# A change to a kernel

A Trainium2 kernel in raw Bass. Each change is traced through the code before it is run; then its result is given, and at the end why.

## The inputs

From the reference program:

~~~python
kernel_name = 'mk_gnn_ffn_d1_gnn_r8_4c6cfe'
~~~

The reference program's inputs, by name, type and shape:

~~~text
x: float32 [384, 1024]
src: int32 [6144]
dst: int32 [6144]
edge_type_5: int32 [6144]
L0_gnn_edge_type_weights: float32 [4]
L0_gnn_wq: float32 [1024, 1024]
L0_gnn_bq: float32 [1024]
L0_gnn_wk: float32 [1024, 1024]
L0_gnn_bk: float32 [1024]
L0_gnn_wv: float32 [1024, 1024]
L0_gnn_bv: float32 [1024]
L0_gnn_wiq: float32 [1024, 1024]
L0_gnn_biq: float32 [1024]
L0_gnn_wik: float32 [1024, 1024]
L0_gnn_bik: float32 [1024]
L0_gnn_wiv: float32 [1024, 1024]
L0_gnn_biv: float32 [1024]
L0_gnn_wo: float32 [1024, 1024]
L0_gnn_bo: float32 [1024]
L0_ffn_clip_x: float32 [1]
L0_ffn_clip_down: float32 [1]
L0_ffn_w_gate: float32 [352, 1024]
L0_ffn_w_up: float32 [352, 1024]
L0_ffn_w_down: float32 [1024, 352]
~~~

## The kernel

This version passes the check below. Parts that the changes do not touch are left out, as marked.

~~~python
from contextlib import ExitStack
import concourse.bass as bass
from concourse import mybir
P = 128
ALU = mybir.AluOpType
ACT = mybir.ActivationFunctionType
AX = mybir.AxisListType
F32 = mybir.dt.float32
F32R = mybir.dt.float32r
BF16 = mybir.dt.bfloat16
F16 = mybir.dt.float16
# ... lines 12 to 18 stand in the diff
EPS = 1e-5
# ... lines 20 to 26 stand in the diff
    HALF = F // 2
    D = F // HEADS
    EC = edge_cols.shape[2]
    SPAN = P // 2
    IT = w_gate_up.shape[0] // 2
    I = w_down.shape[2]
# ... lines 33 to 41 stand in the diff
        def sem(name):
            return ctx.enter_context(nc.semaphore(name))
        bank = [ctx.enter_context(nc.psum_tensor(f"bank{b}", [P, 512], F32)) for b in range(8)]
        rows = sb("rows", [P, NT, F], F32)
        raw = [sb(f"raw{r}", [P, F], F32) for r in range(RING)]
        w_hi = [sb(f"w_hi{r}", [P, F], F32R) for r in range(RING)]
        w_lo = [sb(f"w_lo{r}", [P, F], F32R) for r in range(RING)]
# ... lines 49 to 55 stand in the diff
        ones = sb("ones", [P, P], F32)
        bias = sb("bias", [P, 6, KT], F32)
        bo_all = sb("bo_all", [P, F], F32)
        stats = sb("stats", [P, NT, 2, 6], F32)
        mean_var = sb("mean_var", [P, NT, 2], F32)
        newton = sb("newton", [P, 6, NT], F32)
        neg_max = sb("neg_max", [P, 2, NT], F32)
        row_sum = sb("row_sum", [P, 2, NT], F32)
        row_inv = sb("row_inv", [P, 2, NT], F32)
        type_w = sb("type_w", [P, 5, 4], F32)
# ... lines 66 to 68 left out
        q_inv = sb("q_inv", [P, 4], F32)
        extremes = sb("extremes", [P, NT, 2, 2], F32)
        top = sb("top", [P, 24], F32)
        act_scale = sb("act_scale", [P, 2, IT], F32)
        with ExitStack() as early:
            key_parts = sb("key_parts", [P, 2, 192], I32, early)
            keys = sb("keys", [P, 192], F32, early)
            same = sb("same", [P, SPAN // KT, P - 1], BF16, early)
# ... lines 77 to 89 stand in the diff
            gate_s = sb("gate_s", [P, IT, N], F32, late)
# ... lines 91 to 94 left out
        k2_hi = sb("k2_hi", [P, KT, N], F32R)
# ... lines 96 to 105 left out
        with ExitStack() as early:
            normed = sb("normed", [P, NT, F], F32, early)
        yT_hi = sb("yT_hi", [P, KT, N], F32R)
        yT_lo = sb("yT_lo", [P, KT, N], F32R)
        with ExitStack() as early:
            picked = [sb(f"picked{b}", [P, NT, N], F32, early) for b in range(2)]
            ffn_raw = sb("ffn_raw", [P, 2 * F], F32, early)
            ffn_int = sb("ffn_int", [P, 2 * F], BF16, early)
        probs = [sb(f"probs{b}", [P, NT, N], F32) for b in range(2)]
# ... lines 115 to 118 left out
        edges_landed = sem("edges_landed")
        bo_landed = sem("bo_landed")
# ... lines 121 to 146 stand in the diff
        hi_split = sem("hi_split")
        lo_split = sem("lo_split")
        unit_done = sem("unit_done")
        y_hi_ready = sem("y_hi_ready")
# ... lines 151 to 154 left out
        ffn_ready = sem("ffn_ready")
# ... lines 156 to 158 left out
        scores_done = sem("scores_done")
        scored = sem("scored")
        exp_ready = sem("exp_ready")
        inv_ready = sem("inv_ready")
        probs_ready = sem("probs_ready")
        probs_turned = sem("probs_turned")
# ... lines 165 to 169 left out
        residual_ready = sem("residual_ready")
# ... lines 171 to 188 left out
        ffn_out_ready = sem("ffn_out_ready")
# ... lines 190 to 204 stand in the diff
        @block.sync
        def _(sp):
            for m in range(NT):
                sp.dma_start(rows[:, m, :], x.rearrange("(m p) f -> p m f", p=P)[:, m, :]).then_inc(x_landed[m], 16)
            for r in range(RING):
                sp.dma_start(raw[r][:], weights[r]).then_inc(w_landed[r], 16)
            sp.dma_start(edge_i[:], edge_cols.rearrange("a p c -> p a c")).then_inc(edges_landed, 16)
            sp.wait_ge(keys_cleared, 1)
            for a in range(2):
                sp.dma_start(key_parts[0:EC, a, 0:P], edge_rows[a]).then_inc(edges_landed, 16)
                sp.dma_start(key_parts[64:64 + EC, a, 0:SPAN], edge_rows[a][:, SPAN:P]).then_inc(edges_landed, 16)
            with sp.Fori(1, UNITS // RING) as g:
                for r in range(RING):
                    sp.wait_ge(hi_split, g * RING + (r + 1 - RING))
# ... lines 219 to 221 left out
            for m in range(NT):
                for h in range(2):
                    s = slice(h * HALF, (h + 1) * HALF)
                    sp.wait_ge((out_first, out_second)[h], m + 1)
                    sp.dma_start(out.rearrange("(m p) f -> p m f", p=P)[:, m, s], rows[:, m, s]).then_inc(stored, 16)
            sp.wait_ge(stored, 16 * NT * 2)
        @block.gpsimd
        def _(pool):
            steps = [0]
            def step(ins):
                ins.then_inc(pool_step, 1)
                steps[0] += 1
                pool.wait_ge(pool_step, steps[0])
            step(pool.memset(ones[:], 1.0))
            step(pool.affine_select(out=ident[:], in_=ones[:], compare_op=ALU.is_equal, fill=0.0, base=0,
                                    pattern=[[-1, P]], channel_multiplier=1))
            pool.tensor_copy(ident_b[:], ident[:]).then_inc(ident_ready, 1)
            pool.memset(key_parts[:], -1).then_inc(keys_cleared, 1)
# ... lines 240 to 273 stand in the diff
                    pool.wait_ge(ffn_rounded, j)
                if kind == "gate_up":
                    for g in range(2):
                        pool.dma_start(ffn_raw[:, g * F:(g + 1) * F], w_gate_up[2 * t + g]).then_inc(ffn_landed, 16)
                else:
                    for g in range(2):
                        pool.dma_start(ffn_raw[:, 2 * g * I:(2 * g + 2) * I].rearrange("p (t i) -> p t i", t=2),
                                       w_down[4 * t + 2 * g:4 * t + 2 * g + 2].rearrange("t p i -> p t i")) \
                            .then_inc(ffn_landed, 16)
            def ffn_integers(j):
                width, tiles = (F, 2) if FFN_JOBS[j][0] == "gate_up" else (I, 4)
                pool.wait_ge(ffn_scaled, j + 1)
                for g in range(tiles):
                    s = slice(g * width, (g + 1) * width)
                    step(pool.tensor_scalar(ffn_raw[:, s], ffn_raw[:, s], q_inv[:, g:g + 1], ROUND, ALU.mult, ALU.add))
                if j:
                    pool.wait_ge(ffn_turned, j)
# ... lines 291 to 315 stand in the diff
                                   ALU.mult, ALU.mult).then_inc(diagonals_ready, 1)
            for n in range(2 * NT):
                at = piece(n)
                pool.wait_ge(x_clipped, n + 1)
                pool.tensor_scalar(xqT[at], turned[at], -ROUND, 1.0, ALU.add, ALU.mult).then_inc(xq_ready, 1)
            for m in range(NT):
                pool.wait_ge(ffn_out_ready, m + 1)
                pool.tensor_tensor(rows[:, m, 0:HALF], rows[:, m, 0:HALF], ffn_out[:, m, 0:HALF], ALU.add) \
                    .then_inc(out_first, 1)
        @block.tensor
        def _(pe):
            def three(out_ap, a_hi, a_lo, b_hi, b_lo, first, last):
                pe.matmul(out_ap, a_hi, b_hi, start=first, stop=False)
                pe.matmul(out_ap, a_hi, b_lo, start=False, stop=False)
# ... lines 330 to 347 stand in the diff
                    pe.wait_ge(xT_ready, 2 * NT)
                with pe.Fori(0, GROUPS) as g:
                    for r in range(RING):
                        u = unit(p, g, r)
                        pe.wait_ge(lo_split, u + 1)
                        pe.wait_ge(y_ready, u + 1)
                        for k in range(KT):
                            if p % 2 and r == 0 and k > KT - RING:
                                pe.wait_ge(y_ready, (p - 1) * KT + k + 1 + RING)
                            s = slice(k * P, (k + 1) * P)
# ... lines 358 to 378 stand in the diff
                                              ffn_int[:, g * F + k * P:g * F + (k + 1) * P], ident_b[:])
                else:
                    for it in range(IT):
                        into = bank[4 if it < 2 else 7][:].bitcast(BF16)
                        w = min(P, I - it * P)
                        for q in range(4):
                            c = (4 * (it % 2) + q) * P
                            mm = pe.transpose(into[0:w, c:c + P], ffn_int[:, q * I + it * P:q * I + it * P + w],
                                              ident_b[:])
                mm.then_inc(ffn_turned, 1)
            def scores(h):
                a, c = slice(h % 2 * D, (h % 2 + 1) * D), h // 2
                for m in range(NT):
                    if h:
                        pe.wait_ge(scored, NT * (h - 1) + m + 1)
# ... lines 394 to 396 left out
                    three(bank[m][:, 0:N], q2_hi[a, c, n], q2_lo[a, c, n], k2_hi[a, c, :], k2_lo[a, c, :],
                          True, True).then_inc(scores_done, 1)
            project(0)
            pe.wait_ge(compared, 2 * KT + 1)
# ... lines 401 to 422 stand in the diff
                    for b in range(2):
# ... lines 424 to 427 left out
                        for m in range(NT):
# ... lines 429 to 431 left out
                            mm = three(bank[V2_BANKS[h][m]][:], yT_hi[:, k, n], yT_lo[:, k, n],
                                       w_hi[r][:, s], w_lo[r][:, s], k == 0, k == KT - 1)
# ... lines 434 to 440 stand in the diff
            def turn_probs(h):
                if h:
                    pe.wait_ge(pT_ready, NT * h)
                else:
                    pe.wait_ge(v2_ready, 2 * NT)
                    pe.wait_ge(ffn_ready, 10)
                for m in range(NT):
                    pe.wait_ge(probs_ready, NT * h + m + 1)
                    for c in range(NT):
                        mm = pe.transpose(bank[3 + c][:, m * P:(m + 1) * P], probs[h % 2][:, m, c * P:(c + 1) * P],
                                          ident[:])
                mm.then_inc(probs_turned, 1)
            def values(h):
                first = h // 2 * 2 * D
# ... lines 455 to 543 left out
        def _(act):
            def head(p, g, r):
                n = (r + AHEAD) % RING
                groups = g + (p * GROUPS + (r + AHEAD) // RING)
                act.wait_ge(w_landed[n], groups * 16 + 16)
                act.wait_ge(unit_done, unit(p, g, r) + (AHEAD + 1))
                act.activation(w_hi[n][:], raw[n][:], ACT.Copy).then_inc(hi_split, 1)
            def head_of_first(u):
                act.wait_ge(w_landed[u], 16)
                act.activation(w_hi[u][:], raw[u][:], ACT.Copy).then_inc(hi_split, 1)
            def root(n, m):
                act.wait_ge(var_ready, NT * n + m + 1)
                act.activation(newton[:, 1, m:m + 1], newton[:, 2, m:m + 1], ACT.Sqrt).then_inc(root_ready, 1)
            def normalise(m):
                act.wait_ge(std_ready, m + 1)
                act.activation(normed[:, m, :], rows[:, m, :], ACT.Identity, bias=newton[:, 5, m:m + 1],
                               scale=newton[:, 0, m:m + 1]).then_inc(norm_ready, 1)
            root(0, 0)
            normalise(0)
            root(0, 1)
# ... lines 564 to 576 stand in the diff
            act.wait_ge(act_step, 1)
            act.activation(type_w[:, 2, :], type_w[:, 1, :], ACT.Exp, scale=-1.0).then_inc(act_step, 1)
            act.wait_ge(act_step, 2)
            act.activation(type_w[:, 3, :], type_w[:, 2, :], ACT.Ln, bias=1.0).then_inc(softplus_exp, 1)
            def project(p):
                dst = (yT_hi, q2_hi, yT_hi, k2_hi, yT_hi)[p]
                with act.Fori(0, GROUPS) as g:
                    for r in range(RING):
                        head(p, g, r)
                        act.wait_ge(unit_done, unit(p, g, r) + (1 + RING))
                        act.activation(dst[:, bass.ds(g * RING + r, 1), :].rearrange("p a n -> p (a n)"),
                                       bank[r][:, 0:N], ACT.Identity,
                                       bias=bias[:, p, bass.ds(g * RING + r, 1)]).then_inc(y_hi_ready, 1)
            def take_ffn(j):
                kind, t = FFN_JOBS[j]
                act.wait_ge(ffn_turned, j + 1)
                into = bank[4][:].bitcast(BF16)
                if kind == "gate_up":
                    ins = act.activation(gate_upT[:, :, 0, t * P:(t + 1) * P], into.rearrange("p (k i) -> p k i", k=KT),
                                         ACT.Copy)
                else:
                    ins = act.activation(downT[:, 0:2, 4 * t * P:4 * (t + 1) * P],
                                         into.rearrange("p (t f) -> p t f", t=2), ACT.Copy)
                ins.then_inc(ffn_ready, 1)
            def exponentials(h, tiles):
                b = h % 2
                for m in tiles:
                    act.wait_ge(scored, NT * h + m + 1)
                    act.activation(probs[b][:, m, :], probs[b][:, m, :], ACT.Exp, bias=neg_max[:, b, m:m + 1],
# ... lines 606 to 618 stand in the diff
                for m in range(NT):
                    if m < NT - 1:
                        act.wait_ge(v2_done, 2 * h + m + 1)
                    else:
# ... lines 623 to 628 stand in the diff
            def probs_head(h):
                act.wait_ge(probs_turned, h + 1)
# ... lines 631 to 636 left out
                               bias=bias[a, 5, h // 2:h // 2 + 1]).then_inc(o_hi_ready, 1)
# ... lines 638 to 647 stand in the diff
                    output_head(i - 2)
            for r in range(2, RING + AHEAD):
                head(6, r // RING, r % RING)
# ... lines 651 to 657 left out
            for n in range(2 * NT):
                act.wait_ge(norm2_turned, TURN_ORDER.index(n) + 1)
                act.activation(turned[piece(n)],
                               bank[n][:].rearrange("p (k n) -> p k n", k=4), ACT.Identity, bias=top[:, 8:9],
                               scale=top[:, 6:7]).then_inc(x_rounded, 1)
# ... lines 663 to 667 left out
        def _(dve):
            steps = [0]
            def step(ins):
                ins.then_inc(dve_step, 1)
                steps[0] += 1
                dve.wait_ge(dve_step, steps[0])
            def f32(ap):
                return ap.bitcast(F32)
            def tail(p, g, r):
                n = (r + AHEAD) % RING
                dve.wait_ge(hi_split, unit(p, g, r) + (AHEAD + 1))
                dve.tensor_tensor(w_lo[n][:], raw[n][:], f32(w_hi[n][:]), ALU.subtract).then_inc(lo_split, 1)
            def variance(n, m):
                step(dve.bn_aggr(mean_var[:, m, :], stats[:, m, :, :]))
                dve.tensor_scalar(newton[:, 2, m:m + 1], mean_var[:, m, 1:2], EPS, None, ALU.add).then_inc(var_ready, 1)
            def inverse_std(n, m):
                y, root, v, t, u = (newton[:, i, m:m + 1] for i in range(5))
                dve.wait_ge(root_ready, NT * n + m + 1)
                step(dve.reciprocal(y, root))
# ... lines 687 to 692 stand in the diff
            for m in range(NT + 1):
                if m < NT:
                    dve.wait_ge(x_landed[m], 16)
                    dve.bn_stats(stats[:, m, 0, :], rows[:, m, 0:HALF])
                    step(dve.bn_stats(stats[:, m, 1, :], rows[:, m, HALF:F]))
# ... lines 698 to 704 stand in the diff
                at = (slice(0, P), slice(4 * c, 4 * c + 4), slice(m * P, (m + 1) * P))
# ... lines 706 to 738 stand in the diff
                n = g * (2 * RING) + 2 * r
                own = keys[:, bass.ds(at, w)].unsqueeze(2).to_broadcast([P, w, P - 1])
                later = bass.AP(keys, at + 1, [[keys.shape[1], P], [1, w], [1, P - 1]])
                dve.wait_ge(compared, n + 1)
# ... lines 743 to 752 stand in the diff
                dve.wait_ge(ffn_landed, 32 * (j + 1))
                if kind == "gate_up":
                    view, scale = ffn_raw[:].rearrange("p (t f) -> p t f", t=2), gate_up_scale[:, t, :]
                else:
                    view = ffn_raw[:, 0:4 * I].rearrange("p (t i) -> p t i", t=4)
                    scale = down_scale[:, 4 * t:4 * t + 4]
# ... lines 759 to 761 left out
                dve.reciprocal(q_inv[:, 0:n], scale).then_inc(ffn_scaled, 1)
            def take_ffn(j):
                kind, t = FFN_JOBS[j]
                dve.wait_ge(ffn_turned, j + 1)
                into = bank[7][:].bitcast(BF16)
                if kind == "gate_up":
                    ins = dve.tensor_copy(gate_upT[:, :, 1, t * P:(t + 1) * P], into.rearrange("p (k i) -> p k i", k=KT))
                else:
# ... lines 770 to 824 stand in the diff
                for m in range(NT):
                    s = slice(h * HALF, (h + 1) * HALF)
# ... lines 827 to 832 stand in the diff
                    masked_max(0)
                    inverse_sums(0, range(NT))
            def probs_tail(h):
                for c in range(NT):
                    dve.wait_ge(pT_hi_ready, NT * h + c + 1)
                    dve.tensor_tensor(pT_lo[:, c, :], bank[3 + c][:, 0:N], f32(pT_hi[:, c, :]), ALU.subtract) \
                        .then_inc(pT_ready, 1)
            def output_tail(h):
                a = slice(h % 2 * D, (h % 2 + 1) * D)
                dve.wait_ge(o_hi_ready, h + 1)
                dve.scalar_tensor_tensor(out=yT_lo[a, h // 2, :], in0=bank[6 + h % 2][a, 0:N],
                                         scalar=bias[a, 5, h // 2:h // 2 + 1], in1=f32(yT_hi[a, h // 2, :]),
                                         op0=ALU.add, op1=ALU.subtract).then_inc(o_ready, 1)
# ... lines 846 to 853 stand in the diff
                    inverse_sums(i, range(NT - 1))
                if i <= HEADS:
# ... lines 856 to 862 stand in the diff
                                  ALU.subtract, ALU.mult).then_inc(norm2_ready, 1)
            for h in range(2):
                for m in range(NT):
                    s = slice(h * HALF, (h + 1) * HALF)
                    if h == 0 and m == NT - 1:
                        dve.wait_ge(unit_done, unit(6, 0, RING - 1) + 1 + RING)
                    else:
                        dve.wait_ge(wo_done, (NT - 1) * h + m + 1)
                    dve.wait_ge(residual_ready, NT)
                    step(dve.tensor_tensor_reduce(out=rows[:, m, s], in0=bank[3 * h + m][:], in1=rows[:, m, s], scale=1.0,
                                                  scalar=-3.0e38, op0=ALU.add, op1=ALU.max,
                                                  accum_out=extremes[:, m, h, 0:1]))
# ... lines 875 to 939 left out
def kernel(x, src, dst, edge_type_5, L0_gnn_edge_type_weights, L0_gnn_wq, L0_gnn_bq, L0_gnn_wk, L0_gnn_bk, L0_gnn_wv,
# ... lines 941 to 945 left out
    N, F = x.shape
    KT = F // P
    EC = src.shape[0] // P
# ... lines 949 to 954 left out
        tiles = -(-w.shape[0] // P)
        return np.pad(w, ((0, tiles * P - w.shape[0]), (0, 0))).reshape(tiles, P, w.shape[1])
    weights = np.concatenate([block_units(w) for w in (L0_gnn_wq, L0_gnn_wiq, L0_gnn_wk, L0_gnn_wik, L0_gnn_wv)]
                             + [half_units(w) for w in (L0_gnn_wiv, L0_gnn_wo)])
# ... lines 959 to 961 left out
    arrays = {
# ... lines 963 to 969 left out
        "clips": np.concatenate([np.asarray(L0_ffn_clip_x), np.asarray(L0_ffn_clip_down)]),
        "w_gate_up": np.stack([gate, up], 1).reshape(2 * gate.shape[0], P, F),
        "w_down": row_tiles(L0_ffn_w_down),
    }
    arrays = {name: np.ascontiguousarray(a) for name, a in arrays.items()}
    nc = bacc.Bacc("TRN2", target_bir_lowering=False, num_devices=1)
# ... lines 976 to 981 stand in the diff
~~~

## The check

Each version is built for the chip and then run in the instruction-level simulator with its race detector on. The run must end, and the outputs must be finite and agree with the reference within bounds. A version can fail by a data race, a semaphore race, a deadlock, NaN or inf, wrong values, a read of memory that it has not written, or a refusal by the build. The simulator fills memory that was never written with NaN and refuses most reads of bytes that still belong to an earlier tile. The race detector takes semaphore waits and drains, with what follows from them, as order. Queue order serves between TensorE's matmuls and transposes, except in the row-tile case below; on another engine it does not order a compute instruction's write after an earlier compute instruction's read, whatever the distance. It also counts as data races, when nothing orders them, two engines on one PSUM bank and 32-partition quadrant, reads included; two matmuls from different row tiles of one tiling mode into one bank and quadrant; and two Pool instructions in which different Q7 cores both read or both write the same 16 partitions, the cores being counted from each operand's start partition. A wait on an engine's compute instruction covers its earlier compute instructions. Most reads of SBUF or PSUM bytes last written under another tensor's name are refused, padding included.

## Change 1, to the kernel above

~~~diff
--- before.py
+++ after.py
@@ -12,7 +12,7 @@
 I32 = mybir.dt.int32
 RING = 4
 AHEAD = 2
-HOT_CHUNKS = 3
+LAYERS = 4
 ROUND = 1.5 * 2.0 ** 23
 QMAX = 127.0
 NO_EDGE = -1.0e30
@@ -20,7 +20,7 @@
 HEADS = 16
 FEATURE_MAJOR = 5
 FFN_JOBS = [("gate_up", 0), ("gate_up", 1), ("gate_up", 2), ("down", 0), ("down", 1)]
-def gnn_ffn(nc, x, weights, bias_cols, bo, edge_cols, edge_rows, type_weights, clips, w_gate_up, w_down, out):
+def gnn_ffn(nc, x, weights, bias_cols, bo, edge_cols, edge_rows, type_weights, clips, w_gate_up, w_down, layers, out):
     N, F = x.shape
     NT = N // P
     KT = F // P
@@ -33,9 +33,8 @@
     SCALE = float(D) ** -0.5
     UNITS = weights.shape[0]
     GROUPS = KT // RING
-    HOT_RING = 2 * HOT_CHUNKS
     assert NT == 3 and KT == 8 and D == 64 and UNITS == 7 * KT and IT * P <= N
-    assert EC == HOT_CHUNKS * 2 * KT
+    assert EC % (2 * LAYERS) == 0 and EC <= 64 and 4 * (EC + 1) < 2 ** 20
     with ExitStack() as ctx:
         def sb(name, shape, dt, stack=ctx):
             return stack.enter_context(nc.sbuf_tensor(name, shape, dt))
@@ -49,7 +48,7 @@
         mask = sb("mask", [P, NT, N], F32)
         gate_upT = sb("gate_upT", [P, KT, 2, IT * P], BF16)
         with ExitStack() as early:
-            classes = sb("classes", [P, NT, N], I32, early)
+            classes = sb("classes", [P, NT, N], F32, early)
         downT = sb("downT", [P, IT, F], BF16)
         ident = sb("ident", [P, P], F32)
         ident_b = sb("ident_b", [P, P], BF16)
@@ -77,13 +76,12 @@
             overridden = sb("overridden", [P, SPAN], BF16, early)
             edge_i = sb("edge_i", [P, 3, EC], I32, early)
             edge_f = sb("edge_f", [P, 3, EC], F32, early)
-            code = sb("code", [P, 3, EC], F32, early)
-            place = sb("place", [P, EC], I32, early)
-            count = sb("count", [P, N], F16, early)
-            loops = sb("loops", [P, NT, N], BF16, early)
-            loop_code = sb("loop_code", [P, P], BF16, early)
-            src_hot = [sb(f"src_hot{r}", [P, N], BF16, early) for r in range(HOT_RING)]
-            dst_hot = [sb(f"dst_hot{r}", [P, N], BF16, early) for r in range(HOT_RING)]
+            edge_value = sb("edge_value", [P, 3, EC], F32, early)
+            edge_cell = sb("edge_cell", [P, EC], F32, early)
+            alive = sb("alive", [P, EC], F32, early)
+            spare_cell = sb("spare_cell", [P, 1], F32, early)
+            cell_value = sb("cell_value", [P, 2, EC], I32, early)
+            staged = [sb(f"staged{b}", [P, 2, LAYERS], I32, early) for b in range(2)]
         with ExitStack() as late:
             turned = sb("turned", [P, KT, N], F32, late)
             xqT = sb("xqT", [P, KT, N], BF16, late)
@@ -121,26 +119,29 @@
         w_landed = [sem(f"w_landed{r}") for r in range(RING)]
         ffn_landed = sem("ffn_landed")
         ident_ready = sem("ident_ready")
-        edge_consts = sem("edge_consts")
         dve_step = sem("dve_step")
         act_step = sem("act_step")
         pool_step = sem("pool_step")
         compared = sem("compared")
         dead_ready = sem("dead_ready")
-        hot_ready = sem("hot_ready")
-        hot_used = sem("hot_used")
-        mask_summed = sem("mask_summed")
-        classes_ready = sem("classes_ready")
+        blank_ready = sem("blank_ready")
+        edge_consts = sem("edge_consts")
+        layers_cleared = sem("layers_cleared")
+        cells_ready = sem("cells_ready")
+        edges_staged = sem("edges_staged")
+        chunk_turn = sem("chunk_turn")
+        written = [sem(f"written{g}") for g in range(LAYERS)]
+        layers_landed = sem("layers_landed")
         picked_ready = sem("picked_ready")
         picked_used = sem("picked_used")
         keys_cleared = sem("keys_cleared")
-        codes_ready = sem("codes_ready")
         softplus_exp = sem("softplus_exp")
         mask_ready = sem("mask_ready")
         var_ready = sem("var_ready")
         root_ready = sem("root_ready")
         std_ready = sem("std_ready")
         norm_ready = sem("norm_ready")
+        norm_last_ready = sem("norm_last_ready")
         norm_turned = sem("norm_turned")
         xT_hi_ready = sem("xT_hi_ready")
         xT_ready = sem("xT_ready")
@@ -190,15 +191,14 @@
         out_first = sem("out_first")
         out_second = sem("out_second")
         stored = sem("stored")
-        MASK_BANK = (7, 5, 6)
+        WO_TAILS = (3, 7)
+        layer_rows = (mask, classes, picked[0], picked[1])
         GATE_UP_BANKS = ((0, 1, 2), (3, 4, 5))
         TURN_ORDER = (0, 1, 3, 4, 2, 5)
         V2_BANKS = ((0, 1, 2), (5, 6, 3))
         def piece(n):
             c, m = n // NT, n % NT
             return slice(0, P), slice(4 * c, 4 * c + 4), slice(m * P, (m + 1) * P)
-        def chunk(p, g, r, j):
-            return g * (RING * HOT_CHUNKS) + ((p - 1) * KT + r) * HOT_CHUNKS + j
         def unit(p, g, r):
             return g * RING + (p * KT + r)
         block = ctx.enter_context(nc.Block())
@@ -240,34 +240,20 @@
             pool.dma_start(type_w[:, 0, :], type_weights.partition_broadcast(P)).then_inc(consts_landed, 16)
             pool.dma_start(clip[:, 0, :], clips.partition_broadcast(P)).then_inc(consts_landed, 16)
             pool.dma_start(bias[:], bias_cols).then_inc(consts_landed, 16)
+            pool.memset(picked[0][:], 0.0).then_inc(blank_ready, 1)
+            step(pool.memset(mask[:], 0.0))
+            pool.wait_ge(ident_ready, 1)
+            for m in range(NT):
+                pool.tensor_scalar(mask[:, m, m * P:(m + 1) * P], ident[:], 3.0, 1.0, ALU.mult, ALU.mult) \
+                    .then_inc(blank_ready, 1)
+            step(pool.iota(edge_value[:, 2, :], [[4, EC]], base=4, channel_multiplier=0,
+                           allow_small_or_imprecise_dtypes=True))
+            step(pool.iota(spare_cell[:], [[0, 1]], base=0, channel_multiplier=1, allow_small_or_imprecise_dtypes=True))
+            pool.tensor_scalar(spare_cell[:], spare_cell[:], float(N * N), 1.0, ALU.add, ALU.mult).then_inc(edge_consts, 1)
             for u in range(AHEAD):
                 pool.wait_ge(hi_split, u + 1)
                 pool.tensor_tensor(w_lo[u][:], raw[u][:], w_hi[u][:].bitcast(F32), ALU.subtract).then_inc(lo_split, 1)
             pool.dma_start(bo_all[:], bo.partition_broadcast(P)).then_inc(bo_landed, 16)
-            step(pool.iota(count[:], [[1, N]], base=0, channel_multiplier=0, allow_small_or_imprecise_dtypes=True))
-            step(pool.iota(place[:], [[4, EC]], base=32, channel_multiplier=0))
-            step(pool.tensor_scalar(place[:], place[:], 2.0 ** 23, 1.0, ALU.mult, ALU.mult))
-            pool.wait_ge(ident_ready, 1)
-            step(pool.memset(loops[:], 0.0))
-            for m in range(NT):
-                step(pool.tensor_copy(loops[:, m, m * P:(m + 1) * P], ident_b[:]))
-            pool.tensor_scalar(loop_code[:], ident_b[:], 2.0 ** -97, 1.0, ALU.mult, ALU.mult).then_inc(edge_consts, 1)
-            pool.wait_ge(edges_landed, 16 * 5)
-            step(pool.tensor_copy(edge_f[:], edge_i[:]))
-            kinds = edge_f[:, 2, :]
-            for v, c in ((1.0, 1.0), (2.0, 2.0), (3.0, 4.0)):
-                to = code[:, 0, :] if v == 1.0 else code[:, 1, :]
-                step(pool.tensor_scalar(to, kinds, v, c, ALU.is_equal, ALU.mult))
-                if v != 1.0:
-                    step(pool.tensor_tensor(code[:, 0, :], code[:, 0, :], to, ALU.add))
-            for v, o in ((4.0, ALU.is_ge), (0.0, ALU.is_equal)):
-                step(pool.tensor_scalar(code[:, 1, :], kinds, v, 8.0, o, ALU.mult))
-                step(pool.tensor_tensor(code[:, 0, :], code[:, 0, :], code[:, 1, :], ALU.add))
-            pool.tensor_tensor(code[:, 0, :], code[:, 0, :], place[:].bitcast(F32), ALU.mult).then_inc(codes_ready, 1)
-            pool.wait_ge(norm_ready, NT)
-            pool.wait_ge(bo_landed, 16)
-            for m in range(NT):
-                pool.tensor_tensor(rows[:, m, :], rows[:, m, :], bo_all[:], ALU.add).then_inc(residual_ready, 1)
             def load_ffn(j):
                 kind, t = FFN_JOBS[j]
                 if j:
@@ -291,25 +277,70 @@
                 s = slice(0, tiles * width)
                 pool.tensor_scalar(ffn_int[:, s], ffn_raw[:, s], -ROUND, 1.0, ALU.add, ALU.mult) \
                     .then_inc(ffn_rounded, 1)
+            def tail(p, g, r):
+                n = (r + AHEAD) % RING
+                pool.wait_ge(hi_split, unit(p, g, r) + (AHEAD + 1))
+                pool.tensor_tensor(w_lo[n][:], raw[n][:], w_hi[n][:].bitcast(F32), ALU.subtract).then_inc(lo_split, 1)
             load_ffn(0)
+            with pool.Fori(0, GROUPS) as g:
+                for r in range(RING):
+                    tail(0, g, r)
             ffn_integers(0)
             load_ffn(1)
-            for j in range(4):
+            pool.wait_ge(cells_ready, 1)
+            pool.wait_ge(layers_cleared, 16 * LAYERS)
+            pool.sem_inc(edges_staged, 1)
+            def write_chunks(i, first):
+                for b in range(2):
+                    pool.tensor_copy(staged[b][:], cell_value[:, :, bass.ds(i * (2 * LAYERS) + b * LAYERS, LAYERS)]) \
+                        .then_inc(edges_staged, 1)
+                    pool.wait_ge(edges_staged, i * 2 + b + 2)
+                    for g in range(LAYERS):
+                        if b or not first:
+                            pool.wait_ge(written[g], (i * 2 + b) * 16)
+                        pool.sem_inc(chunk_turn, 1)
+                        pool.indirect_dma_start(layers[g], bass.IndirectOffsetOnAxis(ap=staged[b][:, 0, g:g + 1], axis=0),
+                                                staged[b][:, 1, g:g + 1], None).then_inc(written[g], 16)
+            write_chunks(0, True)
+            with pool.Fori(1, EC // (2 * LAYERS)) as i:
+                write_chunks(i, False)
+            for g in range(LAYERS):
+                pool.wait_ge(written[g], 16 * (EC // LAYERS))
+                pool.dma_start(layer_rows[g][:].bitcast(I32),
+                               layers[g][0:N * N, :].rearrange("(m p n) o -> p m (n o)", p=P, n=N)) \
+                    .then_inc(layers_landed, 16)
+            pool.wait_ge(norm_ready, NT - 1)
+            pool.wait_ge(norm_last_ready, 1)
+            pool.wait_ge(bo_landed, 16)
+            for m in range(NT):
+                pool.tensor_tensor(rows[:, m, :], rows[:, m, :], bo_all[:], ALU.add).then_inc(residual_ready, 1)
+            def add_picked(j):
                 pool.wait_ge(picked_ready, j + 1)
                 if j:
                     pool.wait_ge(picked_used, j)
                 pool.tensor_tensor(mask[:], mask[:], picked[j % 2][:], ALU.add).then_inc(picked_used, 1)
+            ffn_integers(1)
+            load_ffn(2)
+            add_picked(0)
+            add_picked(1)
+            ffn_integers(2)
+            load_ffn(3)
+            add_picked(2)
+            add_picked(3)
             pool.wait_ge(picked_used, 4)
             pool.sem_inc(mask_ready, 1)
-            for j in range(1, len(FFN_JOBS)):
-                ffn_integers(j)
-                if j < len(FFN_JOBS) - 1:
-                    load_ffn(j + 1)
+            ffn_integers(3)
+            load_ffn(4)
+            ffn_integers(4)
             for h in range(HEADS):
                 for m in range(NT):
                     pool.wait_ge(inv_ready, NT * h + m + 1)
                     pool.tensor_scalar(probs[h % 2][:, m, :], probs[h % 2][:, m, :], row_inv[:, h % 2, m:m + 1], 1.0,
                                        ALU.mult, ALU.mult).then_inc(probs_ready, 1)
+                if h in WO_TAILS:
+                    u = WO_TAILS.index(h)
+                    pool.wait_ge(lo_split, unit(6, 0, AHEAD + u))
+                    tail(6, 0, u)
             pool.wait_ge(scored, NT * HEADS)
             for t in range(KT):
                 pool.tensor_scalar(diagonals[:, t * P:(t + 1) * P], ident[:], down_scale[:, t:t + 1], 1.0,
@@ -330,18 +361,17 @@
                 return pe.matmul(out_ap, a_lo, b_hi, start=False, stop=last)
             pe.sem_inc(unit_done, RING)
             pe.sem_inc(y_ready, RING)
-            pe.sem_inc(hot_used, HOT_RING)
             pe.wait_ge(ident_ready, 1)
             for n in range(2 * NT):
                 m, c = n // 2, n % 2
-                pe.wait_ge(norm_ready, m + 1)
+                if m < NT - 1:
+                    pe.wait_ge(norm_ready, m + 1)
+                else:
+                    pe.wait_ge(norm_last_ready, 1)
                 for j in range(4):
                     k = 4 * c + j
                     mm = pe.transpose(bank[2 + n][:, j * P:(j + 1) * P], normed[:, m, k * P:(k + 1) * P], ident[:])
                 mm.then_inc(norm_turned, 1)
-            def loops_half():
-                for m in range(NT):
-                    yield bank[MASK_BANK[m]][:, 0:N], loop_code[:], loops[:, m, :]
             def project(p):
                 src_hi, src_lo = (xT_hi, xT_lo) if p % 2 == 0 else (yT_hi, yT_lo)
                 if p == 0:
@@ -358,21 +388,13 @@
                             mm = three(bank[r][:, 0:N], w_hi[r][:, s], w_lo[r][:, s], src_hi[:, k, :], src_lo[:, k, :],
                                        k == 0, k == KT - 1)
                         mm.then_inc(unit_done, 1)
-                        if p in (1, 2):
-                            for j in range(HOT_CHUNKS):
-                                b = r % 2 * HOT_CHUNKS + j
-                                pe.wait_ge(hot_ready, chunk(p, g, r, j) + 1)
-                                for m in range(NT):
-                                    mm = pe.matmul(bank[MASK_BANK[m]][:, 0:N], src_hot[b][:, m * P:(m + 1) * P],
-                                                   dst_hot[b][:], start=False, stop=False)
-                                mm.then_inc(hot_used, 1)
             def turn_ffn(j):
                 kind, t = FFN_JOBS[j]
                 pe.wait_ge(ffn_rounded, j + 1)
+                if j:
+                    pe.wait_ge(ffn_ready, 2 * j)
                 if kind == "gate_up":
                     for g, b in enumerate((4, 7)):
-                        if t == 0 and b == 7:
-                            pe.wait_ge(classes_ready, 2)
                         into = bank[b][:].bitcast(BF16)
                         for k in range(KT):
                             mm = pe.transpose(into[:, k * P:(k + 1) * P],
@@ -401,22 +423,13 @@
             pe.matmul(bank[4][0:SPAN, 0:EC], overridden[0:EC, :], ident_b[0:EC, 0:EC], start=True, stop=True)
             pe.matmul(bank[4][64:64 + SPAN, 0:EC], overridden[64:64 + EC, :], ident_b[64:64 + EC, 64:64 + EC],
                       start=True, stop=True).then_inc(dead_ready, 1)
-            pe.wait_ge(edge_consts, 1)
-            for into, codes, places in loops_half():
-                pe.matmul(into, codes, places, start=True, stop=False)
             project(1)
+            turn_ffn(0)
             project(2)
-            for into, codes, places in loops_half():
-                mm = pe.matmul(into, codes, places, start=False, stop=True)
-            mm.then_inc(mask_summed, 1)
-            turn_ffn(0)
             project(3)
-            pe.wait_ge(ffn_ready, 2)
             turn_ffn(1)
             project(4)
-            pe.wait_ge(ffn_ready, 4)
             turn_ffn(2)
-            pe.wait_ge(classes_ready, 2 * NT)
             for h in range(2):
                 for r in range(RING):
                     pe.wait_ge(lo_split, unit(5, h, r) + 1)
@@ -434,7 +447,6 @@
                             if k == KT - 1 and m < NT - 1:
                                 mm.then_inc(v2_done, 1)
                     mm.then_inc(unit_done, 1)
-                pe.wait_ge(ffn_ready, 6 + 2 * h)
                 turn_ffn(3 + h)
                 if h == 0:
                     scores(0)
@@ -564,13 +576,16 @@
             head_of_first(0)
             root(0, 2)
             normalise(1)
-            normalise(2)
-            head_of_first(1)
             for n in range(2 * NT):
                 m, c = n // 2, n % 2
                 act.wait_ge(norm_turned, n + 1)
                 act.activation(xT_hi[:, 4 * c:4 * c + 4, m * P:(m + 1) * P],
                                bank[2 + n][:].rearrange("p (k n) -> p k n", k=4), ACT.Copy).then_inc(xT_hi_ready, 1)
+            head_of_first(1)
+            act.wait_ge(blank_ready, NT + 1)
+            for g in range(LAYERS):
+                act.dma_start(layers[g][0:N * N, :].rearrange("(m p n) o -> p m (n o)", p=P, n=N),
+                              (picked[0] if g else mask)[:].bitcast(I32)).then_inc(layers_cleared, 16)
             act.wait_ge(consts_landed, 48)
             act.activation(clip[:, 1, :], clip[:, 0, :], ACT.Exp, scale=-1.0).then_inc(softplus_exp, 1)
             act.activation(type_w[:, 1, :], type_w[:, 0, :], ACT.Abs).then_inc(act_step, 1)
@@ -606,13 +621,12 @@
                                    scale=-1.0, accum_out=row_sum[:, b, m:m + 1]).then_inc(exp_ready, 1)
             project(0)
             project(1)
+            take_ffn(0)
             project(2)
-            take_ffn(0)
             project(3)
             take_ffn(1)
             project(4)
             take_ffn(2)
-            act.wait_ge(mask_ready, 1)
             for h in range(2):
                 for r in range(RING):
                     head(5, h, r)
@@ -623,6 +637,8 @@
                         act.wait_ge(unit_done, unit(5, h, RING - 1) + 1 + RING)
                     act.activation(v2_hi[:, m, h * HALF:(h + 1) * HALF], bank[V2_BANKS[h][m]][:], ACT.Copy) \
                         .then_inc(v2_hi_ready, 1)
+                if h == 0:
+                    act.wait_ge(mask_ready, 1)
                 take_ffn(3 + h)
                 if h == 0:
                     exponentials(0, range(NT))
@@ -638,10 +654,10 @@
             for i in range(1, HEADS + 2):
                 if i < HEADS:
                     exponentials(i, range(NT - 1))
-                if i <= AHEAD:
-                    head(6, 0, i - 1)
                 if i <= HEADS:
                     probs_head(i - 1)
+                if i in WO_TAILS:
+                    head(6, 0, WO_TAILS.index(i))
                 if i < HEADS:
                     exponentials(i, (NT - 1,))
                 if i >= 2:
@@ -687,6 +703,10 @@
                 step(dve.scalar_tensor_tensor(out=t, in0=y, scalar=-0.5, in1=y, op0=ALU.mult, op1=ALU.mult))
                 step(dve.tensor_tensor(u, t, v, ALU.mult))
                 step(dve.scalar_tensor_tensor(out=y, in0=u, scalar=1.5, in1=y, op0=ALU.add, op1=ALU.mult))
+            def normalise_last():
+                m = NT - 1
+                dve.tensor_scalar(normed[:, m, :], rows[:, m, :], mean_var[:, m, 0:1], newton[:, 0, m:m + 1],
+                                  ALU.subtract, ALU.mult).then_inc(norm_last_ready, 1)
             def shift(m):
                 dve.scalar_tensor_tensor(out=newton[:, 5, m:m + 1], in0=mean_var[:, m, 0:1], scalar=-1.0,
                                          in1=newton[:, 0, m:m + 1], op0=ALU.mult, op1=ALU.mult).then_inc(std_ready, 1)
@@ -698,7 +718,10 @@
                     variance(0, m)
                 if m:
                     inverse_std(0, m - 1)
-                    shift(m - 1)
+                    if m < NT:
+                        shift(m - 1)
+                    else:
+                        normalise_last()
             for n in range(2 * NT):
                 m, c = n // 2, n % 2
                 dve.wait_ge(xT_hi_ready, n + 1)
@@ -706,33 +729,33 @@
                 dve.tensor_tensor(xT_lo[at], bank[2 + n][:].rearrange("p (k n) -> p k n", k=4), f32(xT_hi[at]),
                                   ALU.subtract).then_inc(xT_ready, 1)
             dve.wait_ge(edges_landed, 16 * 5)
+            dve.wait_ge(edge_consts, 1)
             step(dve.scalar_tensor_tensor(out=keys[:], in0=key_parts[:, 0, :], scalar=float(N), in1=key_parts[:, 1, :],
                                           op0=ALU.mult, op1=ALU.add))
             dve.sem_inc(compared, 1)
+            step(dve.tensor_copy(edge_f[:], edge_i[:]))
+            dve.tensor_scalar(edge_value[:, 0, :], edge_f[:, 2, :], 0.0, 4.0, ALU.is_equal, ALU.mult)
+            dve.tensor_scalar(edge_value[:, 1, :], edge_f[:, 2, :], 4.0, -1.0, ALU.min, ALU.add)
+            step(dve.scalar_tensor_tensor(out=edge_cell[:], in0=edge_f[:, 0, :], scalar=float(N), in1=edge_f[:, 1, :],
+                                          op0=ALU.mult, op1=ALU.add))
+            dve.tensor_scalar(edge_cell[:], edge_cell[:], spare_cell[:], None, ALU.subtract)
+            step(dve.tensor_tensor(edge_value[:, 0, :], edge_value[:, 0, :], edge_value[:, 1, :], ALU.add))
+            dve.tensor_tensor(cell_value[:, 1, :].bitcast(F32), edge_value[:, 0, :], edge_value[:, 2, :], ALU.add)
             def project(p):
                 dst_lo = (yT_lo, q2_lo, yT_lo, k2_lo, yT_lo)[p]
                 dst_hi = (yT_hi, q2_hi, yT_hi, k2_hi, yT_hi)[p]
                 with dve.Fori(0, GROUPS) as g:
                     for r in range(RING):
-                        tail(p, g, r)
                         if p == 0:
                             find_doubles(g, r)
-                        if p in (1, 2):
-                            for j in range(HOT_CHUNKS):
-                                one_hots(p, g, r, j)
+                        else:
+                            tail(p, g, r)
                         u = unit(p, g, r)
                         dve.wait_ge(y_hi_ready, u + 1)
                         c = bass.ds(g * RING + r, 1)
                         dve.scalar_tensor_tensor(out=dst_lo[:, c, :].rearrange("p a n -> p (a n)"), in0=bank[r][:, 0:N],
                                                  scalar=bias[:, p, c], in1=f32(dst_hi[:, c, :].rearrange("p a n -> p (a n)")),
                                                  op0=ALU.add, op1=ALU.subtract).then_inc(y_ready, 1)
-            def one_hots(p, g, r, j):
-                n = chunk(p, g, r, j)
-                b = r % 2 * HOT_CHUNKS + j
-                dve.wait_ge(hot_used, n + 1)
-                c = bass.ds(n, 1)
-                dve.tensor_scalar(src_hot[b][:], count[:], edge_f[:, 0, c], code[:, 2, c], ALU.is_equal, ALU.mult)
-                dve.tensor_scalar(dst_hot[b][:], count[:], edge_f[:, 1, c], None, ALU.is_equal).then_inc(hot_ready, 1)
             def find_doubles(g, r):
                 w = SPAN // KT
                 at = g * (RING * w) + r * w
@@ -743,10 +766,24 @@
                 dve.tensor_tensor(same[:], own, later, ALU.is_equal).then_inc(compared, 1)
                 dve.wait_ge(compared, n + 2)
                 dve.tensor_reduce(overridden[:, bass.ds(at, w)], same[:], AX.X, ALU.max).then_inc(compared, 1)
+            def masked_max(h):
+                b = h % 2
+                for m in range(NT):
+                    dve.wait_ge(scores_done, NT * h + m + 1)
+                    if h >= 2:
+                        dve.wait_ge(probs_turned, h - 1)
+                    dve.tensor_tensor_reduce(out=probs[b][:, m, :], in0=bank[m][:, 0:N], in1=mask[:, m, :],
+                                             scale=-SCALE, scalar=3.0e38, op0=ALU.add, op1=ALU.min,
+                                             accum_out=neg_max[:, b, m:m + 1]).then_inc(scored, 1)
+            def inverse_sums(h, tiles):
+                b = h % 2
+                for m in tiles:
+                    dve.wait_ge(exp_ready, NT * h + m + 1)
+                    dve.reciprocal(row_inv[:, b, m:m + 1], row_sum[:, b, m:m + 1]).then_inc(inv_ready, 1)
             def pick(j):
                 if j >= 2:
                     dve.wait_ge(picked_used, j - 1)
-                dve.tensor_scalar(picked[j % 2][:], classes[:].bitcast(F32), 2.0 ** (j - 63), type_w[:, 4, j:j + 1],
+                dve.tensor_scalar(picked[j % 2][:], classes[:], 2.0 ** 23 + j, type_w[:, 4, j:j + 1],
                                   ALU.is_equal, ALU.mult).then_inc(picked_ready, 1)
             def ffn_scales(j):
                 kind, t = FFN_JOBS[j]
@@ -770,55 +807,42 @@
                     w = I - 2 * P
                     ins = dve.tensor_copy(downT[0:w, 2, 4 * t * P:4 * (t + 1) * P], into[0:w, 0:4 * P])
                 ins.then_inc(ffn_ready, 1)
-            dve.wait_ge(lo_split, AHEAD)
             project(0)
             dve.wait_ge(dead_ready, 1)
-            dve.wait_ge(codes_ready, 1)
-            step(dve.tensor_scalar(code[:, 1, :], bank[4][:, 0:EC], -1.0, 1.0, ALU.mult, ALU.add))
-            step(dve.tensor_tensor(code[:, 2, :], code[:, 0, :], code[:, 1, :], ALU.mult))
-            project(1)
+            step(dve.tensor_scalar(alive[:], bank[4][:, 0:EC], -1.0, 1.0, ALU.mult, ALU.add))
+            step(dve.tensor_tensor(edge_cell[:], edge_cell[:], alive[:], ALU.mult))
+            dve.tensor_scalar(cell_value[:, 0, :], edge_cell[:], spare_cell[:], None, ALU.add).then_inc(cells_ready, 1)
             ffn_scales(0)
-            project(2)
-            dve.wait_ge(mask_summed, 1)
-            for m in range(NT):
-                sums = bank[MASK_BANK[m]][:, 0:N]
-                dve.tensor_scalar(classes[:, m, :], sums.bitcast(I32), 3 << 23, 64 << 23, ALU.bitwise_and,
-                                  ALU.bitwise_or).then_inc(classes_ready, 1)
-                dve.tensor_scalar(mask[:, m, :], sums, 0.0, NO_EDGE, ALU.is_equal, ALU.mult).then_inc(classes_ready, 1)
             dve.wait_ge(softplus_exp, 2)
             step(dve.tensor_scalar(type_w[:, 4, :], type_w[:, 0, :], 0.0, None, ALU.max))
             step(dve.tensor_tensor(type_w[:, 4, :], type_w[:, 4, :], type_w[:, 3, :], ALU.add))
             step(dve.tensor_scalar(type_w[:, 4, :], type_w[:, 4, :], 1.0 / SCALE, None, ALU.mult))
-            pick(0)
-            pick(1)
             step(dve.tensor_scalar(clip[:, 2, :], clip[:, 1, :], 1.0, None, ALU.add))
             step(dve.reciprocal(clip[:, 3, :], clip[:, 2, :]))
             step(dve.memset(top[:, 8:9], ROUND))
+            dve.wait_ge(lo_split, KT + AHEAD)
+            project(1)
             take_ffn(0)
+            project(2)
             ffn_scales(1)
-            pick(2)
-            pick(3)
             project(3)
             take_ffn(1)
             ffn_scales(2)
+            dve.wait_ge(layers_landed, 16 * LAYERS)
+            dve.tensor_tensor(picked[0][:], picked[0][:], picked[1][:], ALU.max)
+            step(dve.tensor_tensor(classes[:], classes[:], mask[:], ALU.max))
+            step(dve.tensor_tensor(classes[:], classes[:], picked[0][:], ALU.max))
+            step(dve.tensor_scalar(mask[:], classes[:], 0.0, NO_EDGE, ALU.is_equal, ALU.mult))
+            step(dve.tensor_scalar(classes[:], classes[:], 2.0 ** 23, None, ALU.add))
+            bits = classes[:].bitcast(I32)
+            step(dve.tensor_scalar(bits, bits, 3, 0x4B000000, ALU.bitwise_and, ALU.bitwise_or))
+            pick(0)
+            pick(1)
             project(4)
+            pick(2)
+            pick(3)
             take_ffn(2)
             ffn_scales(3)
-            dve.wait_ge(mask_ready, 1)
-            def masked_max(h):
-                b = h % 2
-                for m in range(NT):
-                    dve.wait_ge(scores_done, NT * h + m + 1)
-                    if h >= 2:
-                        dve.wait_ge(probs_turned, h - 1)
-                    dve.tensor_tensor_reduce(out=probs[b][:, m, :], in0=bank[m][:, 0:N], in1=mask[:, m, :],
-                                             scale=-SCALE, scalar=3.0e38, op0=ALU.add, op1=ALU.min,
-                                             accum_out=neg_max[:, b, m:m + 1]).then_inc(scored, 1)
-            def inverse_sums(h, tiles):
-                b = h % 2
-                for m in tiles:
-                    dve.wait_ge(exp_ready, NT * h + m + 1)
-                    dve.reciprocal(row_inv[:, b, m:m + 1], row_sum[:, b, m:m + 1]).then_inc(inv_ready, 1)
             for h in range(2):
                 for r in range(RING):
                     tail(5, h, r)
@@ -827,6 +851,8 @@
                     dve.wait_ge(v2_hi_ready, NT * h + m + 1)
                     dve.tensor_tensor(v2_lo[:, m, s], bank[V2_BANKS[h][m]][:], f32(v2_hi[:, m, s]), ALU.subtract) \
                         .then_inc(v2_ready, 1)
+                if h == 0:
+                    dve.wait_ge(mask_ready, 1)
                 take_ffn(3 + h)
                 if h == 0:
                     ffn_scales(4)
@@ -846,8 +872,6 @@
             for i in range(1, HEADS + 3):
                 if i < HEADS:
                     masked_max(i)
-                if i <= AHEAD:
-                    tail(6, 0, i - 1)
                 if i >= 3:
                     output_tail(i - 3)
                 if i < HEADS:
@@ -856,7 +880,8 @@
                     probs_tail(i - 1)
                 if i < HEADS:
                     inverse_sums(i, (NT - 1,))
-            for r in range(2, RING + AHEAD):
+            dve.wait_ge(lo_split, unit(6, 0, AHEAD + len(WO_TAILS)))
+            for r in range(len(WO_TAILS), RING + AHEAD):
                 tail(6, r // RING, r % RING)
             def normalise(m):
                 dve.tensor_scalar(normed2[:, m, :], rows[:, m, :], mean_var[:, m, 0:1], newton[:, 0, m:m + 1],
@@ -976,6 +1001,7 @@
     args = [nc.dram_tensor(name, a.shape, mybir.dt.from_np(a.dtype), kind="ExternalInput").ap()
             for name, a in arrays.items()]
     out = nc.dram_tensor("out_rows", (N, F), F32, kind="ExternalOutput").ap()
-    gnn_ffn(nc, *args, out)
+    layers = [nc.dram_tensor(f"layer{g}", (N * N + P, 1), mybir.dt.int32, kind="Internal").ap() for g in range(LAYERS)]
+    gnn_ffn(nc, *args, layers, out)
     result = run_bass_kernel_spmd(nc, [arrays], core_ids=[0])
     return result.results[0]["out_rows"]
~~~

### Trace

1. Hunks in order.
- Constants: `HOT_CHUNKS` goes and `LAYERS = 4` comes.
- SBUF: `classes` becomes F32; the one-hot buffers go; `edge_value`, `edge_cell`, `alive`, `spare_cell`, `cell_value` and `staged` join the first `early` stack.
- Semaphores: `blank_ready`, `layers_cleared`, `cells_ready`, `edges_staged`, `chunk_turn`, `written`, `layers_landed` and `norm_last_ready` are new.
- Pool: blanks, iotas, project-0 tails, scatters, layer loads, new FFN order, two tails of unit 6.
- PE: the mask matmuls in banks 5, 6 and 7 go; `turn_ffn(0)` moves ahead of project 2.
- ACT: one normalise less, four clearing DMAs, later `mask_ready`, heads at i = 3 and 7.
- DVE: last normalise, cell arithmetic, layer merge.
- Host: four Internal DRAM layers of N*N + P rows.

2. Normalisation. DVE at m = 1 and 2 does `shift(0)` and `shift(1)`, and at m = 3 `normalise_last()`. `std_ready` reaches 2 and ACT needs 2. PE takes tiles 0 and 1 on `norm_ready` and tile 2 on `norm_last_ready`; Pool waits for both before adding `bo_all`. ACT issues `root(0, 2)` before `normalise(1)`, so DVE is not stuck.

3. Project-0 tails on Pool. `lo_split` gets 2 from the opening loop and 8 from the Fori. DVE does `dve.wait_ge(lo_split, KT + AHEAD)`, which is 10, before its tail for unit 10. After `tail(5,1,3)` the count is 50. Pool at h = 3 waits for 50 and makes 51, at h = 7 waits for 51 and makes 52. DVE waits for 52 and makes the last four, 56 in all. The two writers never increment unordered.

4. Values. Type 0 gives 4 - 1 = 3, types 1 to 3 give 0 to 2, and 4 or more gives 3. With 4(c+1) added every edge exceeds the diagonal's 3.0, and a later chunk wins the max. Adding 2^23 and masking with 3 leaves 2^23 + class, as `pick` compares. `staged` copies int32: cells stay below 147,584, and small floats' bit patterns have few significant bits, so the Pool copy would be exact even through fp32.

5. Duplicate indices in one scatter? The skill page on DMA says that indices must be unique within one DMA. `overridden` marks an edge with a later equal key in its chunk; its cell becomes `spare_cell`, N*N + p, different per partition. Closed, and rows above N*N are never read.

6. Scatter order, EC = 48, 12 chunks per layer. i=0,b=1 waits for `written[g]` 16; i=1,b=0 for 32; i=5,b=1 for 176; the end for 192. `staged[0]` is rewritten at i=1 after every `written[g]` passed 16, so its reader is done; `staged[1]` follows 32. `edges_staged` begins at 1, first wait 2, second 3. The counts are exact.

7. Blanks. `blank_ready` reaches 4 before ACT reads `mask` and `picked[0]`. Pool waits for `layers_cleared` 64 before scattering and before refilling these tiles. DVE waits for `layers_landed` 64. `classes` shares bytes with `downT`; ACT's and DVE's `take_ffn(3)` follow `mask_ready`, which follows all four picks. This alias is guarded.

8. Bank 4. DVE reads it into `alive` with `step`, then makes `lo_split` 11, which PE needs for unit 10 in project 1, so `turn_ffn(0)` follows. The old `classes_ready` waits guarded only the removed mask sums.

9. Deadlock. Pool's `ffn_integers(1)` needs `ffn_scaled` 2, given after project 2. PE's `turn_ffn(1)` needs `ffn_rounded` 2, after the layer loads. DVE's `pick(2)` needs `picked_used` 1, and Pool's third addition needs `pick(2)` after project 4. `load_ffn(2)` precedes `add_picked(0)`, so `ffn_scales(2)` can finish. No cycle appears.

10. How long do the new `early` tensors live? That stack closes, `late` is opened over it and closes, then `k2_hi = sb("k2_hi", [P, KT, N], F32R)` follows at the outer level. By the printed stack use, `k2_hi` begins where `early` began, unless lines 91-94 hold an outer tensor; those lines are left out. Sizes: `key_parts` 1536, `keys` 768, `same` 2032, `overridden` 128, `edge_i`, `edge_f` and `edge_value` 576 each, `edge_cell` and `alive` 192 each. `cell_value` and `staged` therefore lie near bytes 6600 to 7050. A `k2_hi` chunk is 1536 bytes, so chunk 4, bytes 6144 to 7679, covers them.

11. Is that write ordered after the Pool reads? ACT writes `k2_hi` in `project(3)`, chunk 4 at unit 28, on `unit_done` from PE. PE there depends on `lo_split` and `y_ready`, now from DVE. Before project 3 DVE waits on `take_ffn(0)` and on `ffn_landed` 64; `load_ffn(1)` stands before the scatters on Pool. ACT's `take_ffn(0)` needs `ffn_rounded` 1, also before them.

12. The first waits that follow the scatters are `take_ffn(1)` on ACT and DVE and `turn_ffn(1)` on PE, all after project 3. So neither the `staged` copies from `cell_value` nor the scatters' reads of `staged` are ordered against `k2_hi`. In the old code the one-hots were consumed by PE in project 2, which ordered them before project 3; the new Pool readers have no such chain.

13. Forecast: counts, values and deadlock checks close. The exposed place is the byte reuse of `cell_value` and `staged` by `k2_hi`, with no wait between Pool's reads and ACT's write. The layout rests partly on left-out lines; if it holds, the race detector should report unordered accesses even when the timing is kind.

Verdict before the run: it fails with a data race (chance of passing: 36 in 100).

### Result

The version failed with a data race.

~~~text
RaceCondition: Single-core race (core 0)
WRITE(k2_hi) without proper synchronization with prior op READ(cell_value) which is Pool instruction #39, but this WRITE is only synchronized with Pool instructions through #36.
Prior Instruction I-194 :  PL TensorCopy out=[dt.int32@staged0_set:[[8, 128], [1, 8]]] in=[dt.int32@cell_value_set:[[96, 128], [48, 2], [1, 4]]]  update:S[edges_staged]++1
Current Instruction I-2673 : ACT Activation out=[dt.float32r@k2_hi_set:R[Activation_tmp_2671][[3072, 128], [1, 384]]] in=[dt.float32@bank0_set:[[512, 128], [1, 384]], dt.float32@bias_set:R[Activation_tmp_2665][[48, 128], [1, 1]], 1, 0] func=ActivationFunctionType.Identity  update:S[y_hi_ready]++1
~~~

## Trying a fix

Steps 10 to 12 found this fault: Pool #39, I-194, copies `cell_value` into `staged0`, and ACT's I-2673 writes `k2_hi` over those bytes in `project(3)`, synchronized only through Pool #36. ACT must wait for the finished scatters before its first `k2_hi` write.

~~~diff
--- before.py
+++ after.py
@@ -624,4 +624,5 @@
             take_ffn(0)
             project(2)
+            act.wait_ge(layers_landed, 16 * LAYERS)
             project(3)
             take_ffn(1)
~~~

The count of 64 arrives only after Pool has passed every final `written` wait, so it covers all copies from `cell_value` and all scatter reads of both `staged` buffers, for every chunk of `k2_hi`. Pool reaches those loads without anything from project 3, so no cycle is seen, and no space is added. The remaining risk is a second race, hidden in left-out allocations or in the moved `mask_ready` waits. Chance of passing: 77 in 100.

The patched version passed the check.

The run confirms that the wait cures the fault in the simulator; the patched version was not run on a chip. It orders more than needed: "before its first `k2_hi` write" is too strong, since by step 10's layout the shared bytes lie in chunk 4. ACT's part of project 3 gives up its overlap with the scatters and with the four layer loads, whose landing `k2_hi` does not need.

## Why change 1 failed

The deciding rule is in the Trainium skill's architecture overview: engines run in parallel and synchronize only through semaphores. Closing a stack hands its bytes on but orders nothing. Before the change PE consumed the one-hots in projects 1 and 2, which ordered those reads before `project(3)`. A chip has the same hazard, since an early ACT write would corrupt cell indices or values; whether it would strike was not run.

The trace in hindsight. Steps 10 to 12 decided it and hold. Recounted, `cell_value` starts near byte 6580 and the second `staged` ends near 7028, before any padding, inside the range that step 10 gives to chunk 4. Step 1 misnames the stack: the first `early` stack holds `classes`, and the new tensors join the second, which opens with `key_parts`; the byte count of step 10 uses the right one. Its "two tails of unit 6" are the tails that Pool makes for `p = 6`, after which `lo_split` is 51 and 52; unit 6 itself lies in project 0. Step 10 rested on lines 91-94, left out; the reported conflict settles that `k2_hi` and `cell_value` share bytes. The patched version bears out the count and deadlock checks of steps 3, 6 and 9 in the simulator, with one more wait on ACT. The exposure of `staged` in step 12 is not named by the message, and the added wait covers it as well. Only the history in step 12 is incomplete: PE consumed one-hots in project 1 as well, which leaves its conclusion as it is.

To carry over. When a change adds or moves an access to a scoped buffer, find the tensors that inherit its bytes and check that the buffer's last accesses, by every engine and DMA, are ordered before the first write of the shared bytes under the new name.
